# A change to a kernel

A Trainium2 kernel in raw Bass. Each change is traced through the code before it is run; then its result is given, and at the end why.

## The inputs

From the reference program:

~~~python
kernel_name = 'mk_seq_preln_d2_jaxref_r8_13ab1d'
~~~

The reference program's inputs, by name, type and shape:

~~~text
L0_attn_q: float32 [4, 256, 512]
L0_attn_w_qkv: float32 [6144, 512]
L0_attn_w_dense: float32 [512, 4096]
L0_ffn_A: float32 [64, 16, 512]
L0_ffn_B: float32 [64, 512, 16]
L0_ffn_Wr: float32 [64, 512]
L1_attn_Wq: float32 [4096, 512]
L1_attn_Wk: float32 [1024, 512]
L1_attn_Wv: float32 [1024, 512]
L1_attn_Wo: float32 [512, 4096]
L1_attn_q_norm_w: float32 [128]
L1_attn_k_norm_w: float32 [128]
L1_ffn_gate_q: int32 [1792, 512]
L1_ffn_gate_absmax: float32 [14336]
L1_ffn_up_q: int32 [1792, 512]
L1_ffn_up_absmax: float32 [14336]
L1_ffn_down_q: int32 [512, 1792]
L1_ffn_down_absmax: float32 [14336]
~~~

## The kernel

This version passes the check below. Parts that the changes do not touch are left out, as marked.

~~~python
import numpy as np
import concourse.bass as bass
from concourse import mybir
from contextlib import ExitStack
F32 = mybir.dt.float32
F32R = mybir.dt.float32r
I32 = mybir.dt.int32
ALU = mybir.AluOpType
ACT = mybir.ActivationFunctionType
AX = mybir.AxisListType
P = 128
BATCH, SEQ, D = 4, 256, 512
TOK = BATCH * SEQ
NT = TOK // P
DC = D // P
HALF = 512
GROUPS, HEADS = 8, 4
HD = 128
EXPERTS, RANK, TOPK = 64, 16, 16
ER = EXPERTS * RANK
EC = ER // P
FF = 1792
MT = FF // P
LN_EPS, RMS_EPS = 1e-5, 1e-6
MASKED = -1e30
TAKEN = -3e38
SCALE = float(np.float32(1.0) / np.sqrt(np.float32(HD)))
LORA_SCALE = 32.0 / RANK
K, Q0, Q1, Q2, Q3, V = range(6)
WT = 6
EARLY = 2 * MT
# ... lines 32 to 35 left out
def nf4_lines():
    def fused(q, scale, bias):
        return np.float32(np.float64(q) * np.float64(scale) + np.float64(bias))
    def in_two(q, scale, bias):
        return np.float32(np.float32(np.float32(q) * scale) + bias)
    def near(v, count):
        up = down = np.float32(v)
        yield up
        for _ in range(count):
            up, down = np.nextafter(up, np.float32(np.inf)), np.nextafter(down, np.float32(-np.inf))
            yield up
            yield down
    lines = []
    for sign, first in ((1, 8), (1, 10), (1, 12), (1, 14), (-1, 0), (-1, 2), (-1, 4), (-1, 6)):
        ends = [(q - 7, np.float32(sign) * NF4[q]) for q in (first, first + 1)]
        found = None
        for scale in near(ends[1][1] - ends[0][1], 60):
# ... lines 53 to 63 left out
def alibi_slopes():
    start = 2 ** (-2 ** (-(np.log2(GROUPS * HEADS) - 3)))
    return [float(np.float32(start * start ** i)) for i in range(GROUPS * HEADS)]
def slot_steps(b, rms, projects, first=False):
    half = 0 if b in (1, 2) else 1
    ahead = 0 if b == 0 else 1
    tiles = [K, Q0, Q1] if b in (1, 3) else [Q2, Q3, V]
    if not projects:
        tiles = []
    t = [("tile", x, half, ahead) for x in tiles]
    s = [] if first else [("pt_split",)]
    dequants = projects and not rms and not first
    if dequants:
        s += [("dq_lines", 0)]
    norms = [b - 2] if not projects and b >= 2 else []
    s += norm_begin(norms, "pool") if norms else []
    if projects or b == 1:
        s += [("scores", 0), ("mask", 0), ("max", 0, 0)] + t[0:1] + [("max", 1, 0)]
    s += [("exp", 0), ("normalise", 0)]
    s += t[1:2] + ([] if rms and not first else [("exp", 1)])
    roots = rms and b in (1, 3) and (projects or b == 1)
    if roots:
        s += [("q_rms_turn", 1 if b == 1 else 0)]
    s += [] if first else [("pv",)]
    if rms and not first:
        s += [("exp", 1)]
    if roots:
        s += [("roots", 1 if b == 1 else 0)]
    if rms and tiles and tiles[0] == K:
        s += [("k_rms", half)]
    s += t[2:3] + [("normalise", 1)]
    if dequants:
        s += [("dq_lines", 1), ("dq_top", 0)]
    ahead = not projects and b < 3
    if ahead and not roots:
        s += [("scores", 1)]
    s += [] if first else [("out", 0)]
    if ahead and not roots:
        s += [("mask", 1), ("max", 0, 1), ("max", 1, 1)]
    s += [("norm_write", batch, "act") for batch in norms]
    if tiles and tiles[-1] == V:
        s += [("v_turn", half)]
    if roots:
        s += [("k_norm", 1 if b == 1 else 0)]
    if dequants:
        s += [("dq_top", 1), ("dq_value",)]
    if not projects and rms and b in (1, 2):
        s += [("ffn_hi", k) for k in (2 * b - 2, 2 * b - 1)] + [("ffn_lo", k) for k in (2 * b - 2, 2 * b - 1)]
    s += [] if first else [("out", 1)]
    if not projects:
        s += [("scores", 1), ("mask", 1), ("max", 0, 1), ("max", 1, 1)] if ahead and roots else []
        s += [("norm_turn", batch) for batch in norms]
    if rms and tiles:
        s += [("q_rms", half, 0 if tiles[0] == K else 1)]
    if first and not rms:
        s += [("dq_first",)]
    return s + [("transpose",)]
def norm_begin(batches, who):
    s = [("norm_stats", batches), ("norm_root", batches, who)]
    return s + ([("norm_write", batches[0], "dve")] if who == "dve" else [])
def lead_steps(rms):
    if rms:
        return norm_begin([3], "dve") + [
            ("tile", K, 0, 0), ("tile", V, 0, 0), ("tile", Q0, 0, 0), ("norm_turn", 3), ("k_rms", 0),
            ("tile", Q1, 0, 0), ("v_turn", 0), ("q_rms", 0, 0), ("tile", Q2, 0, 0), ("tile", Q3, 0, 0), ("q_rms", 0, 1),
            ("tile", K, 1, 0), ("q_rms_turn", 0), ("roots", 0), ("tile", Q0, 1, 0), ("k_norm", 0), ("k_rms", 1),
            ("tile", Q1, 1, 0), ("q_rms", 1, 0)]
    s = norm_begin([0, 1], "dve") + [("norm_turn", 0), ("norm_write", 1, "dve"), ("norm_turn", 1)]
    s += norm_begin([2, 3], "dve") + [("tile", K, 0, 0), ("norm_turn", 2), ("norm_write", 3, "dve")]
    s += [("tile", Q0, 0, 0), ("norm_turn", 3)] + [("tile", x, 0, 0) for x in (Q1, Q2, Q3, V)] + [("v_turn", 0)]
    return s + [("tile", x, 1, 0) for x in (K, Q0, Q1)]
def tail_steps():
    return [("pt_split",)] + norm_begin([2], "pool") + [("pv",), ("norm_write", 2, "act"), ("out", 0), ("out", 1),
                                                        ("norm_turn", 2)]
RING_STEPS = ("tile", "k_rms", "v_turn", "q_rms", "q_rms_turn", "k_norm", "out")
NORM_STEPS = ("norm_stats", "norm_root", "norm_write", "norm_turn")
SIDE = 2
class Tally:
    def __init__(self):
        self.turns, self.n = 0, 0
    def up(self, by=1):
        self.n += by
    def value(self):
        return self.turns + self.n
class Ring(Tally):
    def __init__(self):
        super().__init__()
        self.mains, self.last = 0, [0, 0, 0]
    def take(self, side=False):
        bank = SIDE if side else self.mains % 2
        before = self.last[bank]
        self.up()
        self.mains += not side
        self.last[bank] = self.n
        return bank, before
def turn_loop(eng, count, grows, body):
    with eng.Fori(0, count) as i:
        starts = [t.n for t, _ in grows]
        for t, by in grows:
            t.turns = i * by
        body(i)
    for (t, by), n in zip(grows, starts):
        assert t.n == n + by, (t.n - n, by)
        t.turns, t.n = 0, n + by * count
        if isinstance(t, Ring):
            t.last = [v + by * (count - 1) for v in t.last]
def build(nc, x_in, w_attn, w_dense, lora_a, lora_wr, lora_b, norm_w, codes, absmax, kept, out):
    with ExitStack() as ctx:
        def sem(name):
            return ctx.enter_context(nc.semaphore(name))
        def sb(name, shape, dt=F32, scope=ctx):
            return scope.enter_context(nc.sbuf_tensor(name, shape, dt))
        def psum(name, shape):
            return ctx.enter_context(nc.psum_tensor(name, shape, F32))
        x = sb("x", [P, NT, D])
        xt_hi = sb("xt_hi", [P, DC, TOK], F32R)
        xt_lo = sb("xt_lo", [P, DC, TOK], F32R)
        ident = sb("ident", [P, P])
        xn = sb("xn", [P, 2, D])
        bn = sb("bn", [P, NT, 6])
        mv = sb("mv", [P, NT, 2])
        var_eps = sb("var_eps", [P, NT])
        rstd = sb("rstd", [P, NT])
        newton = sb("newton", [P, NT])
        shift = sb("shift", [P, NT])
        scores1 = psum("scores1", [P, HEADS, SEQ])
        scores0 = psum("scores0", [P, HEADS, P])
        turned = psum("turned", [P, 3, HEADS, P])
        ring = psum("ring", [P, 2, 512])
        s_x = [sem(f"s_x_loaded{t}") for t in range(NT)]
        s_ident = sem("s_ident")
        s_const = sem("s_const")
        s_norm_w = sem("s_norm_w")
        s_ring_full = sem("s_ring_full")
        s_ring_hi = sem("s_ring_hi")
        s_ring_free = sem("s_ring_free")
        s_xn = sem("s_xn")
        s_scores = sem("s_scores")
        s_max = sem("s_max")
        s_exp = sem("s_exp")
        s_prob = sem("s_prob")
        s_turned = sem("s_turned")
        s_pt_hi = sem("s_pt_hi")
        s_pt_lo = sem("s_pt_lo")
        s_pv = sem("s_pv")
        s_ot_hi = sem("s_ot_hi")
        s_ot_lo = sem("s_ot_lo")
        s_w_raw = [sem(f"s_w_raw{r}") for r in range(3)]
        s_wd_raw = [sem(f"s_wd_raw{r}") for r in range(2)]
        s_w = sem("s_w")
        s_wd = sem("s_wd")
        s_pool = sem("s_pool")
        s_dve = sem("s_dve")
        s_sq = sem("s_sq")
        s_sq_split = sem("s_sq_split")
        s_k_ready = sem("s_k_ready")
        s_roots = sem("s_roots")
        s_out = sem("s_out_stored")
        def mm3(o, l_hi, l_lo, r_hi, r_lo, start=True, stop=True):
            nc.tensor.matmul(o, l_lo, r_hi, start=start, stop=False)
            nc.tensor.matmul(o, l_hi, r_lo, start=False, stop=False)
            return nc.tensor.matmul(o, l_hi, r_hi, start=False, stop=stop)
        def as_f32(ap):
            return ap.bitcast(F32)
        pe_ring, act_ring, dve_ring, pool_ring = Ring(), Ring(), Ring(), Tally()
        ring_banks = [ring[:, 0, :], ring[:, 1, :], turned[:, 2, :, :].rearrange("p a b -> p (a b)")]
        act_hi, dve_hi, dve_chain, pool_chain = Tally(), Tally(), Tally(), Tally()
        act_sq, dve_sq, pool_sq, pe_sq = Tally(), Tally(), Tally(), Tally()
        pool_w, sp_w = Tally(), Tally()
        def hold(eng):
            eng.nop(nofuse=True)
        def dve_link(ins):
            ins.then_inc(s_dve, 1)
            dve_chain.up()
            nc.vector.wait_ge(s_dve, dve_chain.value())
        def pool_link(ins):
            ins.then_inc(s_pool, 1)
            pool_chain.up()
            nc.gpsimd.wait_ge(s_pool, pool_chain.value())
        def roots(eng, link, y, v, tmp):
            link(eng.tensor_scalar(y.bitcast(I32), v.bitcast(I32), -0.5, float(0x5F3759DF), ALU.mult, ALU.add))
            for _ in range(3):
                link(eng.tensor_tensor(tmp, y, y, ALU.mult))
                if eng is nc.vector:
                    link(eng.scalar_tensor_tensor(tmp, tmp, -0.5, v, ALU.mult, ALU.mult))
                    link(eng.scalar_tensor_tensor(y, tmp, 1.5, y, ALU.add, ALU.mult))
                else:
                    link(eng.tensor_tensor(tmp, tmp, v, ALU.mult))
                    link(eng.tensor_scalar(tmp, tmp, -0.5, 1.5, ALU.mult, ALU.add))
                    link(eng.tensor_tensor(y, y, tmp, ALU.mult))
        def pe_ring_bank(pe, side=False):
            bank, before = pe_ring.take(side)
            if not isinstance(pe_ring.turns, int) or before > 0:
                pe.wait_ge(s_ring_free, pe_ring.turns + before)
            return ring_banks[bank]
        def pe_ring_done(ins):
            ins.then_inc(s_ring_full, 1)
        def act_ring_tile(act, side=False):
            bank, _ = act_ring.take(side)
            act.wait_ge(s_ring_full, act_ring.value())
            return ring_banks[bank]
        def act_ring_hi(ins):
            ins.then_inc(s_ring_hi, 1)
            act_hi.up()
        def dve_ring_tile(dve, after_hi=False, side=False):
            bank, _ = dve_ring.take(side)
            if after_hi:
                dve_hi.up()
                dve.wait_ge(s_ring_hi, dve_hi.value())
            else:
                dve.wait_ge(s_ring_full, dve_ring.value())
            return ring_banks[bank]
        def dve_ring_free(ins):
            ins.then_inc(s_ring_free, 1)
        s_var = sem("s_var")
        s_shift = sem("s_shift")
        dve_normed, pe_normed, dve_vars, pool_vars, act_shifts = Tally(), Tally(), Tally(), Tally(), Tally()
        def dve_norm_stats(dve, batches):
            tiles = [t for b in batches for t in (2 * b, 2 * b + 1)]
            for t in tiles:
                if dve_normed.n < NT:
                    dve.wait_ge(s_x[t], 16)
                elif t == tiles[0]:
                    dve.wait_ge(s_ring_free, dve_ring.value())
                st = nc.vector.bn_stats(bn[:, t, :], x[:, t, :])
                dve_normed.up()
            dve_link(st)
            for t in tiles:
                st = nc.vector.bn_aggr(mv[:, t, :], bn[:, t, :])
            st.then_inc(s_var, 1)
        def norm_root(eng, link, batches):
            tiles = slice(2 * batches[0], 2 * batches[-1] + 2)
            link(eng.tensor_scalar(var_eps[:, tiles], mv[:, tiles, 1], LN_EPS, None, ALU.add))
            roots(eng, link, rstd[:, tiles], var_eps[:, tiles], newton[:, tiles])
        def dve_norm_write(b):
            for t in (2 * b, 2 * b + 1):
                nc.vector.tensor_scalar(xn[:, t % 2, :], x[:, t, :], mv[:, t, 0:1], rstd[:, t:t + 1],
                                  ALU.subtract, ALU.mult).then_inc(s_xn, 1)
        def dve_norm(dve, step):
            if step[0] == "norm_stats":
                dve_norm_stats(dve, step[1])
                dve_vars.up()
            elif step[0] == "norm_root" and step[2] == "dve":
                dve.wait_ge(s_var, dve_vars.value())
                norm_root(nc.vector, dve_link, step[1])
            elif step[0] == "norm_write" and step[2] == "dve":
                dve_norm_write(step[1])
            elif step[0] == "norm_turn":
                dve_norm_turn(dve, step[1])
        def pool_norm(pool, step):
            if step[0] == "norm_stats":
                pool_vars.up()
            elif step[0] == "norm_root" and step[2] == "pool":
                pool.wait_ge(s_var, pool_vars.value())
                norm_root(nc.gpsimd, pool_link, step[1])
                tiles = slice(2 * step[1][0], 2 * step[1][-1] + 2)
                pool_link(nc.gpsimd.tensor_tensor(shift[:, tiles], mv[:, tiles, 0], rstd[:, tiles], ALU.mult))
                nc.gpsimd.tensor_scalar(shift[:, tiles], shift[:, tiles], -1.0, 0.0, ALU.mult,
                                        ALU.add).then_inc(s_shift, 1)
            elif step[0] == "norm_turn":
                pool_ring.up(2)
        def pe_norm_turn(pe, b):
            for t in range(2 * b, 2 * b + 2):
                tile = pe_ring_bank(pe)
                pe_normed.up()
                pe.wait_ge(s_xn, pe_normed.value())
                for c in range(DC):
                    ins = nc.tensor.transpose(tile[:, c * P:(c + 1) * P], xn[:, t % 2, c * P:(c + 1) * P],
                                              ident[:, :])
                pe_ring_done(ins)
            xt_at[b] = pe_ring.n
        def act_norm(act, step):
            if step[0] == "norm_root" and step[2] == "pool":
                act_shifts.up()
            elif step[0] == "norm_write" and step[2] == "act":
                act.wait_ge(s_shift, act_shifts.value())
                act.wait_ge(s_ring_free, act_ring.value())
                for t in (2 * step[1], 2 * step[1] + 1):
                    nc.scalar.activation(xn[:, t % 2, :], x[:, t, :], ACT.Identity, bias=shift[:, t:t + 1],
                                         scale=rstd[:, t:t + 1]).then_inc(s_xn, 1)
            elif step[0] == "norm_turn":
                act_norm_turn(act, step[1])
        xt_at = [0] * BATCH
        def act_norm_turn(act, b):
            for t in range(2 * b, 2 * b + 2):
                tile = act_ring_tile(act)
                act_ring_hi(nc.scalar.copy(xt_hi[:, :, t * P:(t + 1) * P],
                                           tile.rearrange("p (c q) -> p c q", c=DC)))
        def dve_norm_turn(dve, b):
            for t in range(2 * b, 2 * b + 2):
                tile = dve_ring_tile(dve, after_hi=True)
                at = slice(t * P, (t + 1) * P)
                dve_ring_free(nc.vector.tensor_tensor(
                    xt_lo[:, :, at], tile.rearrange("p (c q) -> p c q", c=DC), as_f32(xt_hi[:, :, at]),
                    ALU.subtract))
        w_raw = sb("w_raw", [P, 3, DC * P])
        w_hi = sb("w_hi", [P, WT, DC, P], F32R)
        w_lo = sb("w_lo", [P, WT, DC, P], F32R)
        wd_raw = sb("wd_raw", [P, 2, D])
        wd_hi = sb("wd_hi", [P, HEADS, D], F32R)
        wd_lo = sb("wd_lo", [P, HEADS, D], F32R)
# ... lines 365 to 376 left out
        def dequant_buffers(scope, name):
            lv = sb(f"lv_{name}", [P, 8, D], F32, scope)
            deq = sb(f"deq_{name}", [P, 2, D], F32, scope)
            return lv, deq
        def code_buffers(scope, name):
            code = sb(f"code_{name}", [P, 2, D], F32, scope)
            am = sb(f"absmax_{name}", [P, 2, D], F32, scope)
            return code, am
        def sp_load_codes(sp, j, par, code, am):
            sp.dma_start(code[:, par, :].bitcast(I32), codes[j, :, :]).then_inc(s_codes[par], 16)
            for side in range(2):
                sp.dma_start(am[64 * side:64 * side + 64, par, :],
                             absmax[j, side, :].partition_broadcast(64)).then_inc(s_codes[par], 16)
        def pool_centre(pool, count, par, code):
            pool.wait_ge(s_codes[par], 48 * count)
            hold(nc.gpsimd)
            nc.gpsimd.tensor_scalar(code[:, par, :], code[:, par, :].bitcast(I32), -7.0, 1.0, ALU.add,
                                    ALU.mult).then_inc(s_centred, 1)
        def act_lines(act, j, par, half, code, lv):
            if half == 0:
                act.wait_ge(s_centred, j + 1)
            for q in range(4 * half, 4 * half + 4):
                scale, offset = lines[q]
                ins = nc.scalar.activation(lv[:, q, :], code[:, par, :], ACT.Copy, bias=offset, scale=scale)
            ins.then_inc(s_lines, 1)
        def dve_top(dve, j, half, lv):
            at = 4 * half
            dve.wait_ge(s_lines, 2 * j + half + 1)
            dve_link(nc.vector.scalar_tensor_tensor(lv[:, at:at + 2, :], lv[:, at:at + 2, :], 0.0,
                                                    lv[:, at + 2:at + 4, :], ALU.max, ALU.max))
            nc.vector.tensor_tensor(lv[:, at, :], lv[:, at, :], lv[:, at + 1, :], ALU.max).then_inc(s_tops, 1)
        def pool_value(pool, j, par, lv, deq, am):
            pool.wait_ge(s_tops, 2 * j + 2)
            hold(nc.gpsimd)
            pool_link(nc.gpsimd.tensor_tensor(deq[:, par, :], lv[:, 0, :], lv[:, 4, :], ALU.subtract))
            nc.gpsimd.tensor_tensor(deq[:, par, :], deq[:, par, :], am[:, par, :], ALU.mult).then_inc(s_deq, 1)
        RING_TURN = [2 * WT + 2 + 2 * BATCH, 2 * WT + 2 + 2 * BATCH + 2 + 4 + 2 + 2]
        def split_steps(pool, dst_hi, dst_lo, src, sem_done):
            hold(nc.gpsimd)
            pool_link(nc.gpsimd.tensor_scalar(dst_hi, src, 1.0, 0.0, ALU.mult, ALU.add))
            nc.gpsimd.tensor_tensor(dst_lo, src, as_f32(dst_hi), ALU.subtract).then_inc(sem_done, 1)
        ROWS = HEADS + 1
        def attention(layer, scope):
# ... lines 420 to 454 left out
            def q_slot(b, k):
                return slice(b * SEQ + k * P, b * SEQ + (k + 1) * P)
# ... lines 457 to 459 left out
            def pe_steps(pe, steps, g, b):
                n = None if b is None else S0 + 4 * g + b
                pe_ring.last = [pe_ring.n] * 3
                for step in steps:
                    if step[0] == "tile":
                        _, X, half, ahead = step
                        tile = pe_ring_bank(pe)
                        if b is None and X == K:
                            pe.wait_ge(s_ring_free, xt_at[2 * half + 1])
                        if half == 0:
                            pe.wait_ge(s_w, WT * (GROUPS * layer + g + ahead) + X + 1)
# ... lines 471 to 513 left out
                    elif step[0] == "v_turn":
                        tile = pe_ring_bank(pe, side=True)
                        pe.wait_ge(s_ring_free, pe_ring.turns + v_at[0])
                        for q in range(HALF // P):
                            ins = nc.tensor.transpose(tile[:, q * P:(q + 1) * P], vt[:, q * P:(q + 1) * P],
# ... lines 519 to 538 left out
                    elif step[0] == "q_rms_turn":
# ... lines 540 to 543 left out
                        else:
                            pe.wait_ge(s_ring_free, pe_ring.value() - 1)
                        hold(nc.tensor)
                        for q in range(HALF // P):
# ... lines 548 to 560 left out
                    elif step[0] == "transpose":
# ... lines 562 to 566 left out
                        for k in range(2):
                            if k == 1:
                                pe.wait_ge(s_ring_free, pe_ring.turns + pe_ring.last[SIDE])
                            for h in range(HEADS):
                                ins = nc.tensor.transpose(turned[:, 1 + k, h, :],
# ... lines 572 to 627 left out
            def dve_steps(dve, steps, g, b):
                n = None if b is None else S0 + 4 * g + b
                for step in steps:
# ... lines 631 to 720 left out
                    elif step[0] == "roots":
                        half = step[1]
                        dve.wait_ge(s_ring_free, dve_ring.turns + dve_ms[0])
                        roots(nc.vector, dve_link, root[:, half, :, :], ms[:, :, :], ms_tmp[:, :, :])
                        dve_link(nc.vector.reciprocal(ms[:, :, :], root[:, half, :, :]))
# ... lines 726 to 740 left out
            def pool_steps(pool, steps, g, b, refill=True, final=False):
                if b is not None:
                    squares_used[0] = pool_ring.n
                for step in steps:
# ... lines 745 to 750 left out
                    if step[0] == "tile":
                        _, X, half, ahead = step
                        if rms and X != V:
                            pool_sq.up()
                            part = half if X == K else (half + 1 + X - Q0) % 2
                            pool.wait_ge(s_sq, pool_sq.value())
                            if squares_used[0]:
# ... lines 758 to 762 left out
                    elif step[0] == "k_norm":
                        cols = slice(step[1] * HALF, (step[1] + 1) * HALF)
                        keys = k_raw[:, step[1], :]
                        pool.wait_ge(s_ring_free, pool_ring.value())
                        hold(nc.gpsimd)
                        nc.gpsimd.tensor_scalar(kt_f[:, 2 * step[1]:2 * step[1] + 2, :],
                                                keys.rearrange("p (b s) -> p b s", b=2)[:, :, 0:P],
                                                1.0, 0.0, ALU.mult, ALU.add)
                        split_steps(pool, kt_hi[:, cols], kt_lo[:, cols], keys, s_k_ready)
                    elif step == ("out", 1) and b == 0 and g is not GROUPS:
                        pool.wait_ge(s_ring_full, pool_ring.value())
                        pool_split_wd(pool)
                    elif step[0] == "dq_first":
                        pool_centre(pool, 1, 0, code)
                    elif step[0] == "dq_value":
                        pool.wait_ge(s_kept, 16 * (4 * g + b - 1) + 16)
                        pool_value(pool, 4 * g + b - 1, (b - 1) % 2, lv, deq, am)
                        if not (final and b == 0):
                            pool_centre(pool, 2 * g + b // 2 + 1, b % 2, code)
                    elif step[0] == "ffn_lo":
                        ffn_lo(pool, step[1])
            def sp_keep(sp, g, b, final):
                j, par = 4 * g + b - 1, (b - 1) % 2
                sp.wait_ge(s_deq, j + 1)
                sp.dma_start(kept[j, :, :], deq[:, par, :]).then_inc(s_kept, 16)
                if not (final and b in (0, 3)):
                    sp_load_codes(sp, j + 2, par, code, am)
            def sp_steps(sp, steps, g, b, refill=True, final=False):
                for step in steps:
                    if step[0] == "tile" and step[2] == 1 and refill:
                        sp_load_w(sp, step[1], GROUPS * layer + g + step[3] + 1)
                    elif step == ("out", 1) and b == 0 and g is not GROUPS:
                        sp_load_wd(sp, GROUPS * layer + g)
                        if not rms:
                            sp_keep(sp, g, b, final)
                    elif step[0] == "dq_first":
                        for j in range(2):
                            sp_load_codes(sp, j, j, code, am)
                    elif step[0] == "dq_value" and b != 0:
                        sp_keep(sp, g, b, final)
            def walk(eng, do, grows, pool_like=False):
                do(eng, lead_steps(rms), 0, None)
                do(eng, slot_steps(0, rms, True, first=True), 0, 0)
                last = GROUPS - 1
                def turn(g, **more):
                    for b in (1, 2, 3):
                        do(eng, slot_steps(b, rms, True), g, b, **more)
                    do(eng, slot_steps(0, rms, True), g + 1, 0, **more)
                if pool_like:
                    turn_loop(eng, last - 1, grows, turn)
                    turn(last - 1, refill=not rms, final=True)
                else:
                    turn_loop(eng, last, grows, turn)
                if do is pe_steps:
                    last_slots[layer] = pe_ring.n
                for b in (1, 2, 3):
                    do(eng, slot_steps(b, rms, False), last, b)
                do(eng, tail_steps(), GROUPS, 0)
            hi_turn = 2 * (WT - 1 - rms) + 2
            def pe(eng):
                walk(eng, pe_steps, [(pe_ring, ring_turn), (pe_sq, 10 * rms), (pe_roots, 2 * rms)])
            def act(eng):
                walk(eng, act_steps, [(act_ring, ring_turn), (act_hi, hi_turn),
                                      (act_sq, 10 * rms)])
            def dve(eng):
                walk(eng, dve_steps, [(dve_ring, ring_turn), (dve_hi, hi_turn),
                                      (dve_chain, 4 * (3 + 2) + (22 if rms else 4 * 2)),
                                      (dve_sq, 10 * rms), (dve_roots, 2 * rms)])
            def pool(eng):
                if layer == 0:
                    nc.gpsimd.memset(deq[:, :, :], 0.0).then_inc(s_kept, 32)
                    for X in range(WT):
                        pool_split_w(eng, X)
                else:
                    eng.wait_ge(s_ring_full, attention_starts[1])
                pool_split_wd(eng)
                walk(eng, pool_steps, [(pool_ring, ring_turn), (pool_chain, WT + HEADS + (12 if rms else 4)),
                                       (pool_sq, 10 * rms), (pool_w, 2), (pool_wd, 2)], True)
            def sp(eng):
                if layer == 0:
                    for X in range(WT):
                        sp_load_w(eng, X, 0)
                sp_load_wd(eng, GROUPS * layer)
                walk(eng, sp_steps, [(sp_w, WT), (sp_wd, HEADS)], True)
            return pe, act, dve, pool, sp
        pool_wd, sp_wd = Tally(), Tally()
        def pool_split_w(pool, X):
            if X % 3 == 0:
                pool_w.up()
            pool.wait_ge(s_w_raw[X % 3], 16 * pool_w.value())
            split_steps(pool, w_hi[:, X, :, :], w_lo[:, X, :, :],
                        w_raw[:, X % 3, :].rearrange("p (c d) -> p c d", c=DC), s_w)
        def pool_split_wd(pool):
            for h in range(HEADS):
                if h % 2 == 0:
                    pool_wd.up()
                pool.wait_ge(s_wd_raw[h % 2], 16 * pool_wd.value())
                split_steps(pool, wd_hi[:, h, :], wd_lo[:, h, :], wd_raw[:, h % 2, :], s_wd)
        def sp_load_w(sp, X, group):
            if not (isinstance(sp_w.turns, int) and sp_w.n < 3):
                sp.wait_ge(s_w, sp_w.value() - 2)
            sp_w.up()
            sp.dma_start(w_raw[:, X % 3, :], w_attn[group, X, :, :]).then_inc(s_w_raw[X % 3], 16)
        def sp_load_wd(sp, group):
            for h in range(HEADS):
                if not (isinstance(sp_wd.turns, int) and sp_wd.n < 2):
                    sp.wait_ge(s_wd, sp_wd.value() - 1)
                sp_wd.up()
                sp.dma_start(wd_raw[:, h % 2, :], w_dense[group, h, :, :]).then_inc(s_wd_raw[h % 2], 16)
# ... lines 872 to 888 left out
        AW = EXPERTS + ER
        UNITS = ER // 256
# ... lines 891 to 904 left out
        def experts(scope):
# ... lines 906 to 929 left out
            def piece(step):
                p = step[1]
                if step[0] == "split_b":
                    at = slice(2 * p, 2 * p + 2)
                    return b_raw[:, at, :], b_hi[:, at, :], b_lo[:, at, :], s_lora_raw[1], UNITS + 1 + p + 1
                at = slice(EXPERTS + 256 * (p - 1), EXPERTS + 256 * p) if p else slice(0, EXPERTS)
                return a_raw[:, :, at], a_hi[:, :, at], a_lo[:, :, at], s_lora_raw[0], p + 1
            def sp(eng):
                eng.wait_ge(s_ring_full, last_slots[0])
                eng.wait_ge(s_kept, 16 * EARLY + 32)
                eng.dma_start(a_raw[:, :, 0:EXPERTS], lora_wr).then_inc(s_lora_raw[0], 16)
                eng.dma_start(a_raw[:, :, EXPERTS:AW], lora_a).then_inc(s_lora_raw[0], 16)
                eng.wait_ge(s_split, UNITS + 1)
                eng.dma_start(b_raw, lora_b).then_inc(s_lora_raw[1], 16)
            def pe(eng):
                scores_at = 0
                for step in expert_steps():
                    b = step[1]
                    if step[0] == "scores":
                        tokens = slice(b * SEQ, (b + 1) * SEQ)
                        tile = pe_ring_bank(eng)
                        if b == 0:
                            eng.wait_ge(s_split, 1)
                        eng.wait_ge(s_ring_free, xt_at[b])
                        for c in range(DC):
                            ins = mm3(tile[0:EXPERTS, 0:SEQ], a_hi[:, c, 0:EXPERTS], a_lo[:, c, 0:EXPERTS],
# ... lines 956 to 958 left out
                    elif step[0] == "turn_scores":
                        eng.wait_ge(s_ring_free, scores_at)
                        if b:
                            eng.wait_ge(s_top, b)
# ... lines 963 to 1016 left out
            def act(eng):
                out_at = 0
                for step in expert_steps():
                    b = step[1]
                    if step[0] in ("split_a", "split_b"):
                        raw, hi, _, landed, count = piece(step)
                        if count == 1:
                            eng.wait_ge(s_ring_free, attention_tiles[0])
                        eng.wait_ge(landed, 32 if landed is s_lora_raw[0] else 16)
                        nc.scalar.copy(hi, raw).then_inc(s_split_hi, 1)
                    elif step[0] == "scores":
# ... lines 1028 to 1045 left out
                    elif step[0] == "turn_gates":
# ... lines 1047 to 1049 left out
                        nc.scalar.copy(gates_hi[:, :].rearrange("p (t q) -> p t q", q=P),
                                       scores0[0:EXPERTS, 0:2, :]).then_inc(s_gates_hi, 1)
                    elif step[0] == "gated":
                        n = UNITS * b + step[2]
# ... lines 1054 to 1064 left out
            def pool(eng):
                eng.wait_ge(s_ring_free, attention_tiles[0])
                ones = ranks[0:EXPERTS, EC // 2:EC, :].rearrange("p c d -> p (c d)")
                pool_link(nc.gpsimd.memset(ones, 1.0))
# ... lines 1069 to 1116 left out
            def router(eng, b):
# ... lines 1118 to 1121 left out
                dve_link(ins)
                nc.vector.tensor_scalar(top_neg[:, :], top[:, :, 0, 0], -1.0, None, ALU.mult).then_inc(s_top, 1)
                for k in range(2):
                    for t in range(2):
# ... lines 1126 to 1142 left out
        TILES = 6
        LAST = MT // 2 - 1
# ... lines 1145 to 1157 left out
        def ffn_source(k):
            return ffn_in["stage"][:, k, :] if k < 4 else ffn_in["deq"][:, k - 4, :]
        def ffn_hi(act, k, i=0):
            if k < 4:
                act.wait_ge(s_staged[k], 16 * (i + 1))
            else:
                act.wait_ge(s_deq, EARLY + 2 * i + k - 4 + 1)
            nc.scalar.copy(wq_hi[:, k, :], ffn_source(k)).then_inc(s_wq_hi, 1)
        def ffn_lo(pool, k, i=0):
            pool.wait_ge(s_wq_hi, TILES * i + k + 1)
            hold(nc.gpsimd)
            nc.gpsimd.tensor_tensor(wq_lo[:, k, :], ffn_source(k), as_f32(wq_hi[:, k, :]),
                                    ALU.subtract).then_inc(s_wq, 1)
        def nf4(scope):
# ... lines 1172 to 1184 left out
            def tops(par, ahead):
                return [("top", par, 0, ahead), ("top", par, 1, ahead), ("value", par, ahead)]
            def splits(ahead, *tiles):
                return [("hi", k, ahead) for k in tiles] + [("lo", k, ahead) for k in tiles]
            opening = [("centre", 0, 0), ("centre", 1, 0), ("unit", 0), ("lines", 0, 0, 0), ("lines", 0, 1, 0)]
# ... lines 1190 to 1210 left out
            def walk(eng, do, grows=()):
                do(eng, opening, 0)
                turn_loop(eng, LAST - 1, grows, lambda i: do(eng, middle, i + 1))
                do(eng, closing, LAST)
            def above(eng, s, v, low=1):
                if not isinstance(v, int) or v >= low:
                    eng.wait_ge(s, v)
            def sp(eng):
                def load_codes(n, par):
                    sp_load_codes(eng, EARLY + n, par, code, am)
                def load_stage(i, k):
                    eng.dma_start(stage[:, k, :], kept[4 * i + k, :, :]).then_inc(s_staged[k], 16)
                def refill(eng, i, more=True):
                    for par in range(2):
                        n = 2 * (i + 1) + par
                        if more:
                            eng.wait_ge(s_deq, EARLY + n + 1)
                            load_codes(n + 2, par)
                    for k in range(4):
                        if more:
                            eng.wait_ge(s_wq, TILES * (i + 1) + k + 1)
                            load_stage(i + 2, k)
# ... lines 1233 to 1244 left out
            def slot_used(eng, i, k, ahead):
                if k in (0, 1):
                    eng.wait_ge(s_gu, 2 * (4 * i + 2) + 2)
                elif k in (2, 3):
                    eng.wait_ge(s_gu, 2 * (4 * i + 3) + 2)
                else:
                    above(eng, s_dn, NT * (i + ahead))
            def act(eng):
                def do(eng, steps, i):
                    for step in steps:
                        if step[0] == "silu":
                            u = 4 * i + step[1]
                            eng.wait_ge(s_gu, 2 * u + 1)
                            above(eng, s_h, u - 1)
                            nc.scalar.activation(sg[:, step[1] % 2, :], gu[step[1] % 2][0],
                                                 ACT.Silu).then_inc(s_silu, 1)
                        elif step[0] == "h_hi":
                            u = 4 * i + step[1]
                            eng.wait_ge(s_h, u + 1)
                            mm, half = step[1] % 2, step[1] // 2
                            nc.scalar.copy(h_hi[:, mm, half * HALF:(half + 1) * HALF],
                                           hf[:, step[1] % 2, :]).then_inc(s_h_hi, 1)
                        elif step[0] == "lines":
                            _, par, half, ahead = step
                            eng.wait_ge(s_deq, EARLY + 2 * (i + ahead) + par)
                            act_lines(eng, EARLY + 2 * (i + ahead) + par, par, half, code, lv)
                        elif step[0] in NORM_STEPS:
                            act_norm(eng, step)
                        elif step[0] == "hi":
                            slot_used(eng, i, step[1], step[2])
                            ffn_hi(eng, step[1], i + step[2])
# ... lines 1276 to 1278 left out
                def do(eng, steps, i):
                    for step in steps:
                        if step[0] in NORM_STEPS:
                            pool_norm(eng, step)
                        elif step[0] == "centre":
                            _, par, ahead = step
                            pool_centre(eng, EARLY // 2 + i + ahead + 1, par, code)
                        elif step[0] == "value":
                            _, par, ahead = step
                            above(eng, s_wq, TILES * (i + ahead - 1) + 4 + par + 1)
                            pool_value(eng, EARLY + 2 * (i + ahead) + par, par, lv, deq, am)
                        elif step[0] == "lo":
                            ffn_lo(eng, step[1], i + step[2])
                walk(eng, do, [(pool_chain, 2)])
            def dve(eng):
                def do(eng, steps, i):
                    for step in steps:
                        if step[0] in NORM_STEPS:
                            dve_norm(eng, step)
                        elif step[0] == "h":
                            u = 4 * i + step[1]
                            eng.wait_ge(s_silu, u + 1)
                            eng.wait_ge(s_gu, 2 * u + 2)
                            nc.vector.tensor_tensor(hf[:, step[1] % 2, :], sg[:, step[1] % 2, :],
                                                    gu[step[1] % 2][1], ALU.mult).then_inc(s_h, 1)
                        elif step[0] == "h_lo":
                            u = 4 * i + step[1]
                            mm, half = step[1] % 2, step[1] // 2
                            cols = slice(half * HALF, (half + 1) * HALF)
                            eng.wait_ge(s_h_hi, u + 1)
                            nc.vector.tensor_tensor(h_lo[:, mm, cols], hf[:, step[1] % 2, :],
                                                    as_f32(h_hi[:, mm, cols]), ALU.subtract).then_inc(s_h_lo, 1)
                        elif step[0] == "top":
                            _, par, half, ahead = step
                            dve_top(eng, EARLY + 2 * (i + ahead) + par, half, lv)
                        elif step[0] == "add":
                            for t in range(4 * step[1], 4 * step[1] + 4):
                                eng.wait_ge(s_dn, NT * i + t + 1)
                                nc.vector.tensor_tensor(x[:, t, :], x[:, t, :], dn[t % 4], ALU.add).then_inc(s_added, 1)
                walk(eng, do, [(dve_chain, 4)])
            def pe(eng):
                def do(eng, steps, i):
                    for step in steps:
                        if step[0] == "unit":
                            k = step[1]
                            u, mm, half = 4 * i + k, k % 2, k // 2
                            cols = slice(half * HALF, (half + 1) * HALF)
                            if isinstance(i, int) and i == 0 and mm == 0:
                                eng.wait_ge(s_ring_free, xt_at[2 * half + 1])
                            above(eng, s_h, u - 1)
                            for kind in range(2):
                                w = 2 * mm + kind
                                if half == 0:
                                    eng.wait_ge(s_wq, TILES * i + w + 1)
                                for c in range(DC):
                                    at = slice(c * P, (c + 1) * P)
                                    ins = mm3(gu[k % 2][kind], wq_hi[:, w, at], wq_lo[:, w, at], xt_hi[:, c, cols],
                                              xt_lo[:, c, cols], start=c == 0, stop=c == DC - 1)
                                ins.then_inc(s_gu, 1)
                        elif step[0] == "down":
                            eng.wait_ge(s_h_lo, 4 * i + 2 * step[1] + 2)
                            if step[1] == 0:
                                eng.wait_ge(s_wq, TILES * i + TILES)
                            for t in range(4 * step[1], 4 * step[1] + 4):
                                above(eng, s_added, NT * i + t - 3)
                                for mm in range(2):
                                    at = slice(t * P, (t + 1) * P)
                                    ins = mm3(dn[t % 4], h_hi[:, mm, at], h_lo[:, mm, at], wq_hi[:, 4 + mm, :],
                                              wq_lo[:, 4 + mm, :], start=mm == 0, stop=mm == 1)
                                ins.then_inc(s_dn, 1)
                        elif step[0] == "norm_turn":
                            pe_norm_turn(eng, step[1])
                walk(eng, do)
            return pe, act, dve, pool, sp
        attention_tiles = [0, 0]
        attention_starts = [0, 0]
        last_slots = [0, 0]
        a_scope, b_scope, c_scope, d_scope = ExitStack(), ExitStack(), ExitStack(), ExitStack()
        with a_scope:
            pe_a, act_a, dve_a, pool_a, sp_a = attention(0, a_scope)
        with b_scope:
            pe_b, act_b, dve_b, pool_b, sp_b = experts(b_scope)
        with c_scope:
            pe_c, act_c, dve_c, pool_c, sp_c = attention(1, c_scope)
        with d_scope:
            pe_d, act_d, dve_d, pool_d, sp_d = nf4(d_scope)
        block = ctx.enter_context(nc.Block())
        @block.tensor
        def _(pe):
            pe.wait_ge(s_ident, 2)
            pe_a(pe)
            attention_tiles[0] = pe_ring.n
            pe_b(pe)
            attention_starts[1] = pe_ring.n
            pe.wait_ge(s_const, 1)
            pe_c(pe)
            attention_tiles[1] = pe_ring.n
            pe_d(pe)
        @block.scalar
        def _(act):
            act_a(act)
            act_b(act)
            act_c(act)
            act_d(act)
        @block.vector
        def _(dve):
            dve.wait_ge(s_ident, 2)
            dve_a(dve)
            dve_b(dve)
            dve.wait_ge(s_norm_w, 32)
            dve_link(nc.vector.tensor_scalar(norm_cols[:, 2:3], norm_cols[:, 0:1], norm_cols[:, 1:2], SCALE,
                                             ALU.mult, ALU.mult))
            dve.wait_ge(s_const, 2)
            dve_c(dve)
            dve_d(dve)
        @block.gpsimd
        def _(pool):
            pool_link(nc.gpsimd.memset(ident[:, :], 0.0))
            pool_link(nc.gpsimd.memset(tri[:, :], 0.0))
            nc.gpsimd.affine_select(out=ident[:, :], in_=ident[:, :], compare_op=ALU.not_equal, fill=1.0,
                                    base=0, pattern=[[-1, P]], channel_multiplier=1).then_inc(s_ident, 1)
            nc.gpsimd.affine_select(out=tri[:, :], in_=tri[:, :], compare_op=ALU.is_ge, fill=MASKED,
                                    base=0, pattern=[[-1, P]], channel_multiplier=1).then_inc(s_ident, 1)
            pool_a(pool)
            pool_link(nc.gpsimd.memset(rel[:, 0:2 * P], 0.0))
            pool_link(nc.gpsimd.memset(rel[:, P:P + 1], 1.0))
            nc.gpsimd.tensor_scalar(pick[:, :], rel[:, 0:2 * P], 1.0, 0.0, ALU.mult, ALU.add).then_inc(s_const, 1)
            for i, slope in enumerate(alibi_slopes()):
                nc.gpsimd.memset(slopes[:, i:i + 1], slope)
            pool.wait_ge(s_const, 1)
            for base, cols in ((0, slice(0, P)), (-P, slice(P, P + SEQ))):
                part = rel[:, cols]
                width = cols.stop - cols.start
                pool_link(nc.gpsimd.iota(part, pattern=[[1, width]], base=base, channel_multiplier=-1,
                                         allow_small_or_imprecise_dtypes=True))
                last = nc.gpsimd.affine_select(out=part, in_=part, compare_op=ALU.is_ge, fill=MASKED,
                                               base=-base, pattern=[[-1, width]], channel_multiplier=1)
                if base == 0:
                    pool_link(last)
            last.then_inc(s_const, 1)
            pool_b(pool)
            pool_c(pool)
            pool_d(pool)
        @block.sync
        def _(sp):
            for t in range(NT):
                sp.dma_start(x[:, t, :], x_in[t * P:(t + 1) * P, :]).then_inc(s_x[t], 16)
            for i in range(2):
                sp.dma_start(norm_cols[:, i:i + 1], norm_w[i, :].rearrange("(p a) -> p a", a=1)).then_inc(s_norm_w, 16)
            sp_a(sp)
            sp_b(sp)
            sp_c(sp)
            sp_d(sp)
def kernel(L0_attn_q, L0_attn_w_qkv, L0_attn_w_dense, L0_ffn_A, L0_ffn_B, L0_ffn_Wr, L1_attn_Wq, L1_attn_Wk,
# ... lines 1433 to 1436 left out
    def attn_tiles(wq, wk, wv):
        q = np.asarray(wq).reshape(GROUPS, HEADS, HD, DC, P)
        k = np.asarray(wk).reshape(GROUPS, 1, HD, DC, P)
        v = np.asarray(wv).reshape(GROUPS, 1, HD, DC, P)
        tiles = np.concatenate([k, q, v], axis=1)
        return tiles.transpose(0, 1, 4, 3, 2).reshape(GROUPS, WT, P, DC * HD)
    def by_chunk(w):
        return np.asarray(w).T.reshape(DC, P, -1).transpose(1, 0, 2)
    def hidden_in(q):
        return np.asarray(q).reshape(MT, P, DC, P).transpose(0, 3, 2, 1).reshape(MT, P, D)
    def hidden_in_absmax(a):
        return np.asarray(a).reshape(MT, P, DC, 2).transpose(0, 3, 2, 1).reshape(MT, 2, D)
    def by_hidden(gate, up):
        return np.stack([gate, up], axis=1).reshape(EARLY, *gate.shape[1:])
# ... lines 1451 to 1469 left out
    args = {n[:-5]: nc.dram_tensor(n, a.shape, mybir.dt.from_np(a.dtype), kind="ExternalInput").ap()
            for n, a in arrays.items()}
    out = nc.dram_tensor("out_dram", (TOK, D), F32, kind="ExternalOutput").ap()
    kept = nc.dram_tensor("kept_dram", (EARLY, P, D), F32, kind="Internal").ap()
# ... lines 1474 to 1477 left out
~~~

## The check

Each version is built for the chip and then run in the instruction-level simulator with its race detector on. The run must end, and the outputs must be finite and agree with the reference within bounds. A version can fail by a data race, a semaphore race, a deadlock, NaN or inf, wrong values, a read of memory that it has not written, or a refusal by the build. The simulator fills memory that was never written with NaN and refuses most reads of bytes that still belong to an earlier tile.

## Change 1, to the kernel above

~~~diff
--- before.py
+++ after.py
@@ -120,6 +120,8 @@
     return s + [("transpose",)]
 def norm_begin(batches, who):
     s = [("norm_stats", batches), ("norm_root", batches, who)]
+    if who == "first":
+        return s + [("norm_write", batches[0], "dve"), ("norm_write", batches[1], "act")]
     return s + ([("norm_write", batches[0], "dve")] if who == "dve" else [])
 def lead_steps(rms):
     if rms:
@@ -128,9 +130,9 @@
             ("tile", Q1, 0, 0), ("v_turn", 0), ("q_rms", 0, 0), ("tile", Q2, 0, 0), ("tile", Q3, 0, 0), ("q_rms", 0, 1),
             ("tile", K, 1, 0), ("q_rms_turn", 0), ("roots", 0), ("tile", Q0, 1, 0), ("k_norm", 0), ("k_rms", 1),
             ("tile", Q1, 1, 0), ("q_rms", 1, 0)]
-    s = norm_begin([0, 1], "dve") + [("norm_turn", 0), ("norm_write", 1, "dve"), ("norm_turn", 1)]
-    s += norm_begin([2, 3], "dve") + [("tile", K, 0, 0), ("norm_turn", 2), ("norm_write", 3, "dve")]
-    s += [("tile", Q0, 0, 0), ("norm_turn", 3)] + [("tile", x, 0, 0) for x in (Q1, Q2, Q3, V)] + [("v_turn", 0)]
+    s = norm_begin([0, 1], "first") + [("norm_turn", 0), ("norm_turn", 1)] + norm_begin([2, 3], "first")
+    s += [("tile", K, 0, 0), ("tile", Q0, 0, 0), ("norm_turn", 2), ("tile", Q1, 0, 0), ("norm_turn", 3)]
+    s += [("tile", x, 0, 0) for x in (Q2, Q3, V)] + [("v_turn", 0)]
     return s + [("tile", x, 1, 0) for x in (K, Q0, Q1)]
 def tail_steps():
     return [("pt_split",)] + norm_begin([2], "pool") + [("pv",), ("norm_write", 2, "act"), ("out", 0), ("out", 1),
@@ -198,6 +200,7 @@
         s_ring_hi = sem("s_ring_hi")
         s_ring_free = sem("s_ring_free")
         s_xn = sem("s_xn")
+        s_xn_early = sem("s_xn_early")
         s_scores = sem("s_scores")
         s_max = sem("s_max")
         s_exp = sem("s_exp")
@@ -295,17 +298,24 @@
             tiles = slice(2 * batches[0], 2 * batches[-1] + 2)
             link(eng.tensor_scalar(var_eps[:, tiles], mv[:, tiles, 1], LN_EPS, None, ALU.add))
             roots(eng, link, rstd[:, tiles], var_eps[:, tiles], newton[:, tiles])
+        xn_early = [None]
+        def xn_of(t):
+            return xn_early[0][:, t % 2, :] if xn_early[0] is not None and t % 4 >= 2 else xn[:, t % 2, :]
         def dve_norm_write(b):
             for t in (2 * b, 2 * b + 1):
-                nc.vector.tensor_scalar(xn[:, t % 2, :], x[:, t, :], mv[:, t, 0:1], rstd[:, t:t + 1],
+                nc.vector.tensor_scalar(xn_of(t), x[:, t, :], mv[:, t, 0:1], rstd[:, t:t + 1],
                                   ALU.subtract, ALU.mult).then_inc(s_xn, 1)
         def dve_norm(dve, step):
             if step[0] == "norm_stats":
                 dve_norm_stats(dve, step[1])
                 dve_vars.up()
-            elif step[0] == "norm_root" and step[2] == "dve":
+            elif step[0] == "norm_root" and step[2] in ("dve", "first"):
                 dve.wait_ge(s_var, dve_vars.value())
                 norm_root(nc.vector, dve_link, step[1])
+                if step[2] == "first":
+                    tiles = slice(2 * step[1][0], 2 * step[1][-1] + 2)
+                    nc.vector.scalar_tensor_tensor(shift[:, tiles], mv[:, tiles, 0], -1.0, rstd[:, tiles], ALU.mult,
+                                                   ALU.mult).then_inc(s_shift, 1)
             elif step[0] == "norm_write" and step[2] == "dve":
                 dve_norm_write(step[1])
             elif step[0] == "norm_turn":
@@ -325,22 +335,27 @@
         def pe_norm_turn(pe, b):
             for t in range(2 * b, 2 * b + 2):
                 tile = pe_ring_bank(pe)
-                pe_normed.up()
-                pe.wait_ge(s_xn, pe_normed.value())
+                if xn_early[0] is not None and t % 4 >= 2:
+                    pe.wait_ge(s_xn_early, t // 4 * 2 + t % 2 + 1)
+                else:
+                    pe_normed.up()
+                    pe.wait_ge(s_xn, pe_normed.value())
                 for c in range(DC):
-                    ins = nc.tensor.transpose(tile[:, c * P:(c + 1) * P], xn[:, t % 2, c * P:(c + 1) * P],
+                    ins = nc.tensor.transpose(tile[:, c * P:(c + 1) * P], xn_of(t)[:, c * P:(c + 1) * P],
                                               ident[:, :])
                 pe_ring_done(ins)
             xt_at[b] = pe_ring.n
         def act_norm(act, step):
-            if step[0] == "norm_root" and step[2] == "pool":
+            if step[0] == "norm_root" and step[2] in ("pool", "first"):
                 act_shifts.up()
             elif step[0] == "norm_write" and step[2] == "act":
                 act.wait_ge(s_shift, act_shifts.value())
-                act.wait_ge(s_ring_free, act_ring.value())
+                if act_ring.n > 0:
+                    act.wait_ge(s_ring_free, act_ring.value())
                 for t in (2 * step[1], 2 * step[1] + 1):
-                    nc.scalar.activation(xn[:, t % 2, :], x[:, t, :], ACT.Identity, bias=shift[:, t:t + 1],
-                                         scale=rstd[:, t:t + 1]).then_inc(s_xn, 1)
+                    nc.scalar.activation(xn_of(t), x[:, t, :], ACT.Identity, bias=shift[:, t:t + 1],
+                                         scale=rstd[:, t:t + 1]).then_inc(
+                                             s_xn if xn_early[0] is None else s_xn_early, 1)
             elif step[0] == "norm_turn":
                 act_norm_turn(act, step[1])
         xt_at = [0] * BATCH
@@ -801,7 +816,10 @@
                     elif step[0] == "dq_value" and b != 0:
                         sp_keep(sp, g, b, final)
             def walk(eng, do, grows, pool_like=False):
+                xn_early[0] = None if rms else p1[:, :, :].rearrange("p h k -> p (h k)").rearrange(
+                    "p (t d) -> p t d", d=D)
                 do(eng, lead_steps(rms), 0, None)
+                xn_early[0] = None
                 do(eng, slot_steps(0, rms, True, first=True), 0, 0)
                 last = GROUPS - 1
                 def turn(g, **more):
@@ -1366,6 +1384,9 @@
         @block.tensor
         def _(pe):
             pe.wait_ge(s_ident, 2)
+            with pe.Fori(0, 6):
+                for h in range(HEADS):
+                    nc.tensor.matmul(scores0[:, h, :], ident[:, :], ident[:, :], start=True, stop=True)
             pe_a(pe)
             attention_tiles[0] = pe_ring.n
             pe_b(pe)
~~~

### Trace

1. Hunks in order.
 - `norm_begin` gains `who == "first"`: the first batch is written by "dve", the second by "act".
 - `lead_steps(False)`: turns 0 and 1, then statistics and writes for 2 and 3, then K, Q0, turn 2, Q1, turn 3, Q2, Q3, V.
 - New semaphore `s_xn_early`.
 - `xn_of` sends tiles with t % 4 >= 2 to `xn_early[0]`; DVE additionally writes `shift` and increments `s_shift` after a "first" root.
 - `pe_norm_turn` waits on `s_xn_early` for those tiles; `act_norm` counts "first" roots, skips the ring wait at ring count 0, and selects the semaphore.
 - `walk` sets `xn_early[0]` to a view of `p1` for the lead when not rms, then None.
 - PE runs 6 × 4 matmuls of `ident` into `scores0` before `pe_a`.

2. Is the view legal, and who writes it? `p1[:, :, :]` becomes "p (h k)", then "(t d)" with d = 512. The allocation of `p1` is in omitted lines. The axis names match `scores1`, [P, 4, 256], that is 1024 elements, giving t = 2 and index t % 2 in {0, 1}. The exact shape and dtype cannot be confirmed from print. The view is only built when `rms` is false. Batches 1 and 3 are tiles 2, 3, 6, 7, and t % 4 is 2 or 3 for each; batches 0 and 2 stay in `xn`. So DVE writes `xn` only, ACT writes `p1` only.

3. Does the closure variable leak to another phase? Each engine traces `walk` itself, sets it before `lead_steps`, and runs `xn_early[0] = None` directly after. The tail, experts, layer-with-rms and nf4 uses therefore see None and keep `xn` and `s_xn`.

4. Semaphore values for the turns. DVE increments `s_xn` for tiles 0, 1, 4, 5 to 1..4. PE waits: t=0 for 1, t=1 for 2, t=4 for 3, t=5 for 4, since `pe_normed.up()` is skipped for the others. `s_xn_early` waits are `t // 4 * 2 + t % 2 + 1`: t=2 gives 1, t=3 gives 2, t=6 gives 3, t=7 gives 4. ACT issues tiles 2, 3, 6, 7 in that order. Later `s_xn` users start at 5 on both sides. The counts agree.

5. Is `shift` ready and complete for ACT? DVE runs
 `nc.vector.scalar_tensor_tensor(shift[:, tiles], mv[:, tiles, 0], -1.0, rstd[:, tiles], ALU.mult, ALU.mult).then_inc(s_shift, 1)`.
 That is -mean·rstd, the same bias that Pool builds. `mv` was waited for through `s_var`, and the last step of `roots` goes through `dve_link`, which waits. The Trainium skill's Vector page warns that a read after a write on one engine needs a semaphore; that link supplies it. Operands are [P, 4] SBUF slices of float32 starting at partition 0, so the quadrant rule is not touched. ACT waits `s_shift` at 1 and at 2, because `act_shifts.up()` happens per "first" root. `rstd` and `x` were finished before DVE raised `s_shift`, x through `s_x[t]`.

6. Can Pool's later `s_shift` increments meet an early wait? Pool's next root waits `s_var` at `pool_vars.value()`; the lead contributes 2 through `norm_stats`, so the next is 3. DVE raises `s_var` to 3 only in a later statistics step, after several links placed behind shift number 2 in its queue. Pool's increment to 3 is therefore after DVE's 2, and ACT's wait of 3 needs all three. No ambiguous increment remains.

7. Reuse of `xn` and `p1` inside the lead. DVE writes batch 2 into `xn` after `dve_norm_turn(0)`, which waits `s_ring_hi`; ACT raised that after `s_ring_full`, which the last PE transpose raised at completion. So the reads of tiles 0 and 1 are over. ACT writes batch 3 into `p1` after `act.wait_ge(s_ring_free, 4)`: two turns of two tiles, consumed by DVE. Reads of tiles 2 and 3 are over. The first ACT write has `act_ring.n` of 0 and nothing earlier in the kernel uses `p1`; layer 0's attention is the first scope.

8. Does the softmax overwrite `p1` while PE still transposes batch 3? `act_norm_turn(3)` waits on `s_ring_full` for both tiles, and `dve_norm_turn(3)` on `s_ring_hi`. Both precede `slot_steps(0, ...)` in their queues, so ACT and DVE have PE's completion before any exp, max or normalise. The exp and normalise lines are omitted; a Pool use of `p1` would have to follow the exp, hence also be after the transposes. That part rests on dataflow rather than a printed line.

9. Ring order and deadlock. All walkers use the same list: ring counts are turn 0 at 1-2, turn 1 at 3-4, K 5, Q0 6, turn 2 at 7-8, Q1 9, turn 3 at 10-11, then Q2 12, Q3 13, V 14. PE's K waits `s_ring_free` for `xt_at[1]` = 4, so `xt` of tokens 0..511 is in place. K of half 1 waits for `xt_at[3]` = 11, already behind it. The number of tiles is unchanged, so bank parity entering the loop is too.
 Is there a cycle? ACT does write 1, turns 0 and 1, write 3, K. Write 1 needs only DVE's first root. Write 3 needs DVE's second root and ring_free 4; DVE reaches both before K. PE's turn 2 needs DVE's write 2, before K on DVE, and turn 3 needs ACT's write 3, before K on ACT. Every dependency points backward in the lists.
 Pool only does `pool_ring.up(2)` per turn and skips a "first" root; its chain is untouched. DVE's link count outside the loop is no constant.

10. Later ACT writes: `if act_ring.n > 0` holds after the lead, so the wait for `xn` readers remains in the slots and tail. Loop turns have no norms, since `norms` needs `not projects`.

11. The matmul loop. Does it read `ident` unwritten? `pe.wait_ge(s_ident, 2)` stands above it, and both increments are needed for 2. `ident` is F32 [128, 128] on both sides, output `scores0[:, h, :]` is 128 float32 columns; four fill one 2 KiB bank. Each has `start=True`, so it overwrites and does not accumulate.
 Do these writes race with others? No engine reads `scores0` before PE's scores. The Trainium skill's PSUM page says PE matmuls complete in program order, so the real scores land last. Their first matmul is in omitted lines; `mm3` defaults to `start=True`. Leftover identity data is then overwritten, and set bits are cleared by that first matmul. No semaphore is incremented in the loop, so none is disturbed; `Fori` is the form `turn_loop` already uses.

12. Weighing. SBUF and PSUM do not grow, and one semaphore is added. Values match: (x - mean)·rstd against x·rstd - mean·rstd differ only by rounding. The riskiest access is ACT's batch 3 write into `p1` over tiles 2 and 3, closed by the ring_free wait of 4; the next is the first exp over `p1`, closed by ACT's own wait on `s_ring_full` in turn 3. Remaining doubt lies in the omitted `p1` allocation and softmax lines. The forecast is a pass.

Verdict before the run: it passes the check (chance of passing: 86 in 100).

### Result

The version passed the check. It also gave the right result on a Trainium2 chip.

## Why change 1 passed

A near version failed with a semaphore race:

~~~text
SemaphoreRace: PE (I-65) waits for semaphore $114 s_xn >= 1, which can be met by DVE (I-5114) (incremented it to 1) and also by Activation (I-3800) (incremented it to 3), Activation (I-3801) (incremented it to 4): on hardware the wait may pass after either.
~~~

From that version to this one:

~~~diff
--- before.py
+++ after.py
@@ -201,4 +201,5 @@
         s_ring_free = sem("s_ring_free")
         s_xn = sem("s_xn")
+        s_xn_early = sem("s_xn_early")
         s_scores = sem("s_scores")
         s_max = sem("s_max")
@@ -335,6 +336,9 @@
             for t in range(2 * b, 2 * b + 2):
                 tile = pe_ring_bank(pe)
-                pe_normed.up()
-                pe.wait_ge(s_xn, pe_normed.value())
+                if xn_early[0] is not None and t % 4 >= 2:
+                    pe.wait_ge(s_xn_early, t // 4 * 2 + t % 2 + 1)
+                else:
+                    pe_normed.up()
+                    pe.wait_ge(s_xn, pe_normed.value())
                 for c in range(DC):
                     ins = nc.tensor.transpose(tile[:, c * P:(c + 1) * P], xn_of(t)[:, c * P:(c + 1) * P],
@@ -351,5 +355,6 @@
                 for t in (2 * step[1], 2 * step[1] + 1):
                     nc.scalar.activation(xn_of(t), x[:, t, :], ACT.Identity, bias=shift[:, t:t + 1],
-                                         scale=rstd[:, t:t + 1]).then_inc(s_xn, 1)
+                                         scale=rstd[:, t:t + 1]).then_inc(
+                                             s_xn if xn_early[0] is None else s_xn_early, 1)
             elif step[0] == "norm_turn":
                 act_norm_turn(act, step[1])
~~~

The riskiest point is that DVE and ACT now normalise different batches at the same time. DVE raises `s_shift` before its own `dve_norm_write`. For the first ACT write `act_ring.n` is 0, so the `s_ring_free` wait is skipped and only `s_shift` gates it. Nothing orders ACT's batch 1 writes against DVE's batch 0 writes.

The near version had both engines increment `s_xn`. Its message says PE's wait `s_xn >= 1` (I-65) can be met by DVE I-5114 or by ACT I-3800 and I-3801. On ACT's increments PE could transpose tile 0 from an `xn` that DVE had not finished; that consequence was not run on a chip.

Here ACT's lead writes increment `s_xn_early`, and PE waits on it for `t % 4 >= 2` with values 1, 2, 3, 4. DVE alone raises `s_xn` to 1..4 in the lead, for tiles 0, 1, 4, 5. Each wait therefore has one producing queue.

Once `xn_early[0]` is None, ACT uses `s_xn` again, but behind `act.wait_ge(s_ring_free, act_ring.value())`, after the earlier turns were consumed. The deciding rule, that a wait must not be met by one engine's increments and also, in their place, by another engine's unordered increments, comes from the message.

The trace in hindsight. Step 4 decides: it counts `s_xn` as 1..4 from DVE and `s_xn_early` as 1..4 from ACT. It checks that the counts agree but never asks whether ACT could meet PE's first wait early, which is what the near version failed on; step 6 asks that question only of `s_shift`. Step 10 names the ring wait that orders ACT's later `s_xn` increments.

Steps 2, 8 and 11 rest partly on left-out lines: the `p1` allocation, its softmax users, and the first scores matmul into `scores0`. The passing run settles these for the simulator, and the chip's right result agrees.

To carry over. When a change splits one producer's writes over two engines that run unordered, check for every wait whether the other engine's increments could reach its value first; matching totals do not show this.
